# A change to a kernel

A Trainium2 kernel in Tile for eight cores. Each change is traced through the code before it is run; then its result is given, and at the end why.

## The inputs

From the reference program:

~~~python
kernel_name = 'mk_audio_tower_d1_tok_audfeat1024_r4_6f4d16'
~~~

The reference program's inputs, by name, type and shape, before any split over the cores:

~~~text
x: bfloat16 [8, 750, 256]
L0_tok_conv_w: bfloat16 [256, 256, 2]
L0_tok_conv_b: bfloat16 [256]
L0_tok_ln_gamma: bfloat16 [256]
L0_tok_ln_beta: bfloat16 [256]
L0_attn_Wq: bfloat16 [1024, 256]
L0_attn_Wk: bfloat16 [256, 256]
L0_attn_Wv: bfloat16 [256, 256]
L0_attn_Wo: bfloat16 [256, 1024]
L0_ffn_wg1: bfloat16 [256, 64]
L0_ffn_bg1: bfloat16 [64]
L0_ffn_wg2: bfloat16 [64, 8]
L0_ffn_w_in: bfloat16 [8, 256, 512]
L0_ffn_w_out: bfloat16 [8, 512, 256]
~~~

## The kernel

This version passes the check below. Lines that stand in the diff are not repeated here, as marked.

~~~python
# ... lines 1 to 3 stand in the diff
BF16 = mybir.dt.bfloat16
F16 = mybir.dt.float16
ACT = mybir.ActivationFunctionType
ALU = mybir.AluOpType
AX = mybir.AxisListType
NT = 3
L = 750
S = 375
D = 256
# ... lines 13 to 19 stand in the diff
    nc = tc.nc
    pe, dve, act, pool, sp = nc.tensor, nc.vector, nc.scalar, nc.gpsimd, nc.sync
    out = outs[0]
    with (
        tc.tile_pool(name="const", bufs=1) as const,
        tc.tile_pool(name="wk", bufs=3) as wk,
# ... lines 26 to 31 stand in the diff
        turn = {"s": 0, "m": 0, "t": 0}
        def bank(kind, slot=None, dt=None):
            if slot is None:
                slot = turn[kind]
                turn[kind] = 1 - slot
# ... lines 37 to 47 stand in the diff
        econ = ct([128, NE], F32, "econ")
        upper = ct([128, 128], BF16, "upper")
        dve.memset(idb[:], 0.0)
        dve.memset(cb0[:], 0.0)
        dve.memset(warm[:], 0.0)
        dve.memset(idl[:], 0.0)
        dve.memset(x_sb[:, 2, :], 0.0)
        dve.memset(on0[:], 1.0)
        dve.memset(nhalf[:], -0.5)
        dve.memset(idh[:], 0.0)
        dve.memset(econ[:], 2.718281828459045)
        dve.memset(upper[:], 1.0)
        wps = bank("m")
        def warmup(n):
            for _ in range(n):
                pe.matmul(wps[:], lhsT=warm[:, 0:128], rhs=warm[:], start=True, stop=True)
        gam = ct([128, D], BF16, "gam")
        bet = ct([128, D], BF16, "bet")
        with tc.manual_schedule(engines={mybir.EngineType.Pool}):
            def eye(t, v):
# ... lines 68 to 83 stand in the diff
        wg2b = ct([64, NE], BF16, "wg2b")
        win = ct([128, NE, 2, 512], BF16, "win")
# ... lines 86 to 100 stand in the diff
            sp.dma_start(out=wg2b[:], in_=ins["L0_ffn_wg2"][:, :])
            for e in range(0, NE, 2):
                for ee in range(2):
                    sp.dma_start(out=win[:, e + ee], in_=ins["L0_ffn_w_in"][e + ee].rearrange("(k p) f -> p k f", p=128))
                for ee in range(2):
                    sp.dma_start(out=wout[:, e + ee], in_=ins["L0_ffn_w_out"][e + ee].rearrange("(f p) d -> p f d", p=128))
        bg1 = ct([64, 1], F32, "bg1")
        wg2 = ct([64, NE], F32, "wg2")
        def transposes(blocks, dst, copy, dt=BF16, ident=None):
            pt = bank("t")
# ... lines 111 to 123 stand in the diff
            return st
        def stat_a(st, name):
            mv = wk.tile([128, 2], F32, name=name + "mv")
            dve.bn_aggr(out=mv[:], in_=st[:])
            ve = wk.tile([128, 1], F32, name=name + "v")
            dve.tensor_scalar(out=ve[:], in0=mv[:, 1:2], scalar1=EPS, scalar2=None, op0=ALU.add)
            r = wk.tile([128, 1], F32, name=name + "r")
            pool.tensor_tensor(out=r[:], in0=ve[:], in1=nhalf[:], op=ALU.pow)
            return mv, r
        def stat_n(mv, r, name):
            nmr = wk.tile([128, 1], F32, name=name + "m")
            dve.scalar_tensor_tensor(out=nmr[:], in0=mv[:, 0:1], scalar=-1.0, in1=r[:], op0=ALU.mult, op1=ALU.mult)
            return nmr
        def conv_bias():
            ps = bank("m")
            pe.matmul(ps[:, 0:D], lhsT=on0[:], rhs=cb0[:], start=True, stop=False)
            return ps
# ... lines 141 to 211 stand in the diff
        h2 = ct([128, NT, D], F32, "h2")
        x2T = ct([128, NT, 2, 128], BF16, "x2T")
        gates = ct([128, NT, NE], F32, "gates")
# ... lines 215 to 221 stand in the diff
            count[0] += 1
            return ct(shape, dt, "%s_%d" % (name, count[0]))
        def copier(eng):
            return act.copy if eng == "A" else dve.tensor_copy
        def add(name, fn, *args):
            ops[name] = lambda slot, eng: fn(name, slot, eng, *args)
        def stat_ops(pre, names, src):
            def f0(n, s, e):
                T[pre + "st"] = sm([128, 6], F32, "st")
                dve.bn_stats(out=T[pre + "st"][:], in_=src())
            def f1(n, s, e):
                T[pre + "mv"] = sm([128, 2], F32, "mv")
                dve.bn_aggr(out=T[pre + "mv"][:], in_=T[pre + "st"][:])
            def f2(n, s, e):
                T[pre + "ve"] = sm([128, 1], F32, "ve")
                dve.tensor_scalar(out=T[pre + "ve"][:], in0=T[pre + "mv"][:, 1:2], scalar1=EPS, scalar2=None, op0=ALU.add)
            def f3(n, s, e):
                T[pre + "r"] = sm([128, 1], F32, "rr")
                pool.tensor_tensor(out=T[pre + "r"][:], in0=T[pre + "ve"][:], in1=nhalf[:], op=ALU.pow)
            for n, f in zip(names, (f0, f1, f2, f3)):
                add(n, f)
        def f_zg2(n, s, e):
            T["zg"] = sm([128, D], F32, "zg")
            pool.tensor_tensor(out=T["zg"][:], in0=T["z2"][:], in1=gam[:], op=ALU.mult)
        def f_hz2(n, s, e):
            pool.tensor_tensor(out=h_sb[:, 2, :], in0=T["zg"][:], in1=bet[:], op=ALU.add)
        def f_nz(n, s, e):
            T["nz2"] = stat_n(T["z2mv"], T["z2r"], "p2")
        def f_z(n, s, e, i):
            T[n] = sm([128, D], F32, n)
            ps, sc, bi = (p1, r1, nmr1) if i == 1 else (p2, T["z2r"], T["nz2"])
            if e == "D":
                dve.tensor_scalar(out=T[n][:], in0=ps[:, 0:D], scalar1=sc[:], scalar2=bi[:], op0=ALU.mult, op1=ALU.add)
                return
            act.activation(out=T[n][:], in_=ps[:, 0:D], func=IDN, scale=sc[:], bias=bi[:])
        def f_zg(n, s, e, i):
            T[n] = sm([128, D], F32, "zg")
            pool.tensor_tensor(out=T[n][:], in0=T["z%d" % i][:], in1=gam[:], op=ALU.mult)
        def f_hz(n, s, e, i):
            pool.tensor_tensor(out=h_sb[:, i, :], in0=T["zg%d" % i][:], in1=bet[:], op=ALU.add)
        stat_ops("z2", ["bnz", "agz", "epz", "pwz"], lambda: p2[:, 0:D])
        add("nz2", f_nz)
        for i in (1, 2):
# ... lines 265 to 271 stand in the diff
        def f_xn(n, s, e, i):
            T[n] = sm([128, D], BF16, "xn")
            if e == "D":
                dve.tensor_scalar(out=T[n][:], in0=h_sb[:, i, :], scalar1=T["x%dr" % i][:], scalar2=T["nm%d" % i][:], op0=ALU.mult, op1=ALU.add)
                return
            act.activation(out=T[n][:], in_=h_sb[:, i, :], func=IDN, scale=T["x%dr" % i][:], bias=T["nm%d" % i][:])
        def f_tr(n, s, e, blocks, ident, dt):
            T[n] = bank("t", s, dt)
            for k, b in enumerate(blocks()):
                pe.transpose(T[n][:, k, :], b, ident[:])
        def f_cp(n, s, e, src, dst, view):
            copier(e)(out=dst(), in_=view(T[src]))
        def halves(key):
            return lambda: [T[key][:, 0:128], T[key][:, 128:256]]
        def f_K(n, s, e, i):
# ... lines 287 to 305 stand in the diff
                add("nm%d" % i, f_nm, i)
                add("xn%d" % i, f_xn, i)
                add("xnT%d" % i, f_tr, halves("xn%d" % i), idb, BF16)
            add("xnc%d" % i, f_cp, "xnT%d" % i, lambda i=i: xnT[:, i], lambda p: p[:, 0:2, :])
            add("K%d" % i, f_K, i)
            add("Kc%d" % i, f_cp, "K%d" % i, lambda i=i: KT[:, :, i, :], lambda p: p[:, 0:256].rearrange("p (x n) -> p x n", x=2))
            for xx, c in enumerate("ab"):
                add("Q%d%s" % (i, c), f_Q, i, xx)
                add("Qc%d%s" % (i, c), f_cp, "Q%d%s" % (i, c), lambda i=i, xx=xx: QT[:, i, xx * 4:xx * 4 + 4, :],
# ... lines 315 to 323 stand in the diff
        add("bgc", f_bgc)
        Vd = ct([128, 4, 65], BF16, "Vd")
        def f_vd(n, s, e):
            pool.tensor_tensor(out=Vd[:], in0=V[:, 2], in1=V[:, 0], op=ALU.subtract)
        add("vd", f_vd)
        def f_S(n, s, e, i, xx, j0):
            T[n] = bank("s", s[0])
            extra = bank("m", s[1]) if i == 2 else None
            T[n + "x"] = extra
            nb = min(i + 1, 2)
            for jj in range(NJ[i]):
                for u in range(2):
                    v, j = (j0 // 2, 2 * u + jj) if i == 2 else (u, j0 + jj)
                    q = QT[v * 64:(v + 1) * 64, i, xx * 4 + j, :]
                    kk = KA[v * 64:(v + 1) * 64, xx]
                    c0 = jj * nb * 128
                    pe.matmul(T[n][:, u, c0:c0 + nb * 128], lhsT=q, rhs=kk[:, max(i - 1, 0) * 128:(i + 1) * 128], start=True, stop=True)
                    if i == 2:
                        pe.matmul(extra[:, j * 128:(j + 1) * 128], lhsT=q, rhs=kk[:, 0:128], start=True, stop=True)
        def f_mg(n, s, e, k):
            dve.copy_predicated(out=T["S%d" % k][:].rearrange("p v (j b c) -> p v j b c", j=2, b=2)[:, :, :, 1, :],
                                mask=upper[:].bitcast(mybir.dt.uint16).unsqueeze(1).unsqueeze(1).to_broadcast([128, 2, 2, 128]),
                                data=T["S%dx" % k][:].rearrange("p (v j c) -> p v j c", v=2, j=2))
        def f_th(n, s, e, k, i):
            act.activation(out=tt[k][:].rearrange("p (u j) k -> p u (j k)", u=2), in_=T["S%d" % k][:, :, 0:NJ[i] * min(i + 1, 2) * 128],
                           func=ACT.Tanh, scale=SC)
        def f_mk(n, s, e, k, i):
            K = (i + 1) * 128
            pool.affine_select(out=tt[k][:, :, K - 128:K], in_=tt[k][:, :, K - 128:K], compare_op=ALU.is_ge, fill=-100.0, base=0,
                               pattern=[[0, 2 * NJ[i]], [-1, 128]], channel_multiplier=1)
        def f_sp(n, s, e, k):
            T["p2", k] = hold.tile([128, 4, 128], F16, name="p2")
            pool.affine_select(out=T["p2", k][:], in_=T["pT", k][:].rearrange("p (h b) q -> p h b q", b=2)[:, :, 1, :],
                               compare_op=ALU.is_ge, fill=0.0, base=0, pattern=[[0, 4], [1, 128]], channel_multiplier=-1)
        def f_fold1(n, s, e, k):
            T["f1", k] = att.tile([128, 8, 64], F16, name="fa")
            dve.tensor_tensor(out=T["f1", k][:], in0=tt[k][:, :, 0:64], in1=tt[k][:, :, 64:128], op=ALU.max)
        def f_fold2(n, s, e, k):
            T["f2", k] = att.tile([128, 8, 32], F16, name="fb")
            dve.tensor_tensor(out=T["f2", k][:], in0=T["f1", k][:, :, 0:32], in1=T["f1", k][:, :, 32:64], op=ALU.max)
        def f_red(n, s, e, k):
            T["mx", k] = att.tile([128, 8], F16, name="mxa")
            dve.tensor_reduce(out=T["mx", k][:], in_=T["f2", k][:], axis=AX.X, op=ALU.max)
        def f_dup(n, s, e, k):
            T["m2", k] = att.tile([128, 8, 2], F16, name="m2a")
            dve.tensor_copy(out=T["m2", k][:], in_=T["mx", k][:].unsqueeze(2).to_broadcast([128, 8, 2]))
        def f_sub0(n, s, e, k):
            if e == "G":
                pool.tensor_tensor(out=tt[k][:], in0=tt[k][:], in1=T["mx", k][:].unsqueeze(2).to_broadcast([128, 8, 128]), op=ALU.subtract)
                return
            tv = tt[k][:].rearrange("p h (a b) -> p h a b", b=2)
            dve.tensor_tensor(out=tv, in0=tv, in1=T["m2", k][:].unsqueeze(2).to_broadcast([128, 8, 64, 2]), op=ALU.subtract)
        def f_max(n, s, e, k, i):
            nh = 2 * NJ[i]
            T["mx", k] = att.tile([128, nh], F32, name="mx%d" % i)
            junk = att.tile([128, 4, 256], F16, name="jk")
            for hh in range(nh):
                dve.tensor_scalar(out=junk[:, hh, :], in0=tt[k][:, hh, :], scalar1=0.0, scalar2=-1000.0, op0=ALU.add, op1=ALU.max,
                                  accum_out=T["mx", k][:, hh:hh + 1])
        def f_sub(n, s, e, k, i):
            if e == "G":
                pool.tensor_tensor(out=tt[k][:], in0=tt[k][:], in1=T["mx", k][:].unsqueeze(2).to_broadcast([128, 4, 256]), op=ALU.subtract)
                return
            for hh in range(2 * NJ[i]):
                dve.tensor_scalar(out=tt[k][:, hh, :], in0=tt[k][:, hh, :], scalar1=T["mx", k][:, hh:hh + 1], scalar2=None, op0=ALU.subtract)
        def f_ex(n, s, e, k, i):
            nblk = 8
            T["pT", k] = hold.tile([128, 8, 128], F16, name="pT")
            act.activation(out=T["pT", k][:, 0:nblk, :], in_=T["T%d" % k][:, 0:nblk, :], func=ACT.Exp, scale=30.0)
        def parts(i):
            return ((0, 1), (1, 1)) if i == 0 else ((0, 2),)
        def f_PV(n, s, e, k, i, xx, j0):
            nj = NJ[i]
            T[n] = []
            for sl, (v0, nv) in zip(s, parts(i)):
                o = bank("m", sl)
                cnt = nv * nj
                ov = o[:, 0:cnt * 65].rearrange("p (h d) -> p h d", h=cnt)
                for q in range(cnt):
                    hh = v0 * nj + q
                    pb = T["pT", k]
                    g = 2 * xx + (j0 // 2 if i == 2 else hh // nj)
                    if i == 0:
                        terms = [(pb[:, hh, :], V[:, 0, g, :])]
                    elif i == 1:
                        terms = [(pb[:, hh * 2 + b, :], V[:, b, g, :]) for b in range(2)]
                    else:
                        terms = [(pb[:, hh * 2, :], V[:, 1, g, :]), (pb[:, hh * 2 + 1, :], V[:, 0, g, :]), (T["p2", k][:, hh, :], Vd[:, g, :])]
                    for b, (lh, rh) in enumerate(terms):
                        pe.matmul(ov[:, q, :], lhsT=lh, rhs=rh, start=(b == 0), stop=(b == len(terms) - 1))
                T[n].append((v0, nv, cnt, ov))
        def f_rc(n, s, e, k, i):
            T["rc", k] = []
            for v0, nv, cnt, ov in T["PV%d" % k]:
                rc = att.tile([128, cnt, 1], F32, name="rc%d_%d" % (i, v0))
                dve.reciprocal(out=rc[:], in_=ov[:, :, 64:65])
                T["rc", k].append(rc)
        def f_nrm(n, s, e, k, i, xx, j0):
            nj = NJ[i]
            og = O_sb[i][:].rearrange("p (x u j) d -> p x u j d", x=2, u=2)
            for (v0, nv, cnt, ov), rc in zip(T["PV%d" % k], T["rc", k]):
                if i == 2:
                    dst, src, sc = og[:, xx, j0 // 2], ov[:, :, 0:64], rc[:].to_broadcast([128, 4, 64])
                else:
                    dst = og[:, xx, v0:v0 + nv, j0:j0 + nj, :]
                    src = ov[:, :, 0:64].rearrange("p (u j) d -> p u j d", u=nv)
                    sc = rc[:].rearrange("p (u j) o -> p u j o", u=nv).to_broadcast([128, nv, nj, 64])
                dve.tensor_tensor(out=dst, in0=src, in1=sc, op=ALU.mult)
        for k, (i, xx, j0) in enumerate(units):
            add("S%d" % k, f_S, i, xx, j0)
            add("th%d" % k, f_th, k, i)
            if i == 2:
                add("mg%d" % k, f_mg, k)
                add("sp%d" % k, f_sp, k)
            else:
                add("mk%d" % k, f_mk, k, i)
            if i == 0:
                for q, f in enumerate((f_fold1, f_fold2, f_red, f_dup, f_sub0)):
                    add("A%d.%d" % (k, q), f, k)
            else:
                add("A%d.0" % k, f_max, k, i)
                add("A%d.1" % k, f_sub, k, i)
            add("T%d" % k, f_tr, lambda k=k, i=i: [tt[k][:, hh, b * 128:(b + 1) * 128] for hh in range(2 * NJ[i]) for b in range(min(i + 1, 2))], idh, F16)
            add("ex%d" % k, f_ex, k, i)
            add("PV%d" % k, f_PV, k, i, xx, j0)
            add("N%d.0" % k, f_rc, k, i)
            add("N%d.1" % k, f_nrm, k, i, xx, j0)
        def f_W(n, s, e, i):
            T[n] = bank("m", s)
            for m in range(8):
                pe.matmul(T[n][:, 0:D], lhsT=T["oTs%d" % i][:, m, :], rhs=woT[:, m, :], start=(m == 0), stop=(m == 7))
        def f_oc(n, s, e, i):
            T["oTs%d" % i] = ct([128, 8, 128], BF16, "oTs%d" % i)
            copier(e)(out=T["oTs%d" % i][:], in_=T["oT%d" % i][:])
        def f_h(n, s, e, i):
            dve.tensor_tensor(out=h2[:, i, :], in0=T["W%d" % i][:, 0:D], in1=h_sb[:, i, :], op=ALU.add)
        def f_y(n, s, e, i):
            T[n] = sm([128, D], BF16, "xn2")
            (pool if e == "G" else dve).tensor_scalar(out=T[n][:], in0=h2[:, i, :], scalar1=T["h%dmv" % i][:, 0:1], scalar2=T["h%dr" % i][:],
                              op0=ALU.subtract, op1=ALU.mult)
        def f_r(n, s, e, i):
            T[n] = bank("m", s)
            for kc in range(2):
                pe.matmul(T[n][0:64, 0:128], lhsT=wg1[:, kc, :], rhs=x2T[:, i, kc, :], start=(kc == 0), stop=(kc == 1))
        def f_rg(n, s, e, i):
            T[n] = sm([64, 128], F32, "gT")
            act.activation(out=T[n][:], in_=T["r%d" % i][0:64, 0:128], func=ACT.Gelu, bias=bg1[:], scale=1.0)
        def f_rl(n, s, e, i):
            T[n] = bank("m", s)
            pe.matmul(T[n][:, 0:NE], lhsT=T["rg%d" % i][:], rhs=wg2[:], start=True, stop=True)
        def f_l0(n, s, e, i):
            T["lg", i] = sm([128, NE], F32, "lg")
            dve.tensor_copy(out=T["lg", i][:], in_=T["rl%d" % i][:, 0:NE])
        def f_l1(n, s, e, i):
            T["m8", i] = sm([128, 8], F32, "m8")
            dve.max(out=T["m8", i][:], in_=T["lg", i][:])
        def f_l2(n, s, e, i):
            T["dl", i] = sm([128, NE], F32, "dl")
            dve.tensor_scalar(out=T["dl", i][:], in0=T["lg", i][:], scalar1=T["m8", i][:, 0:1], scalar2=None, op0=ALU.subtract)
        def f_lp(n, s, e, i):
            T["ex8", i] = sm([128, NE], F32, "ex8")
            pool.tensor_tensor(out=T["ex8", i][:], in0=econ[:], in1=T["dl", i][:], op=ALU.pow)
        def f_g0(n, s, e, i):
            T["sm", i] = sm([128, 1], F32, "sm")
            dve.tensor_reduce(out=T["sm", i][:], in_=T["ex8", i][:], axis=AX.X, op=ALU.add)
        def f_g1(n, s, e, i):
            T["rs", i] = sm([128, 1], F32, "rs")
            dve.reciprocal(out=T["rs", i][:], in_=T["sm", i][:])
        def f_g2(n, s, e, i):
            T["sel", i] = sm([128, NE], F32, "sel")
            dve.tensor_scalar(out=T["sel", i][:], in0=T["lg", i][:], scalar1=T["m8", i][:, 1:2], scalar2=T["rs", i][:],
                              op0=ALU.is_ge, op1=ALU.mult)
        def f_g3(n, s, e, i):
            dve.tensor_tensor(out=gates[:, i, :], in0=T["ex8", i][:], in1=T["sel", i][:], op=ALU.mult)
        W2 = (128, 128, LAST)
        dve.memset(ob[2][:], 0.0)
        def f_G(n, s, e, i, p):
            T[n] = bank("s", s)
            w = W2[i]
            for ee in range(2):
                for f in range(4):
                    for kc in range(2):
                        pe.matmul(T[n][:, ee, f * 128:f * 128 + w], lhsT=win[:, 2 * p + ee, kc, f * 128:(f + 1) * 128],
                                  rhs=x2T[:, i, kc, 0:w], start=(kc == 0), stop=(kc == 1))
        def f_ge(n, s, e, i, p):
            T[n] = hold.tile([128, 2, 4, 128], BF16, name="hT")
            w = W2[i]
            act.activation(out=T[n][:, :, :, 0:w], in_=T["G%d.%d" % (i, p)][:].rearrange("p e (f n) -> p e f n", f=4)[:, :, :, 0:w], func=ACT.Gelu)
        def f_H(n, s, e, i, p, es):
            T[n] = bank("m", s)
            for ee in es:
                T["H", i, 2 * p + ee] = T[n][0:W2[i], ee * D:(ee + 1) * D]
                for f in range(4):
                    pe.matmul(T["H", i, 2 * p + ee], lhsT=T["ge%d.%d" % (i, p)][:, ee, f, 0:W2[i]], rhs=wout[:, 2 * p + ee, f, :],
                              start=(f == 0), stop=(f == 3))
        accs = {}
        seen = {i: 0 for i in range(NT)}
        def f_ac(n, s, e, i, p, ee):
            seen[i] += 1
            acc = accs.get(i, h2[:, i, :])
            dst = ob[i][:] if seen[i] == NE else wk.tile([128, D], F32, name="acc%d" % i)[:]
            x = 2 * p + ee
            w = W2[i]
            dve.scalar_tensor_tensor(out=dst[0:w], in0=T["H", i, x], scalar=gates[0:w, i, x:x + 1],
                                     in1=acc[0:w], op0=ALU.mult, op1=ALU.add)
            accs[i] = dst
            if seen[i] == NE:
                send(i)
        for i in range(NT):
            of = O_sb[i][:].rearrange("p h d -> p (h d)")
            add("oT%d" % i, f_tr, lambda of=of: [of[:, m * 128:(m + 1) * 128] for m in range(8)], idb, BF16)
            add("oc%d" % i, f_oc, i)
            add("W%d" % i, f_W, i)
            add("h%d.0" % i, f_h, i)
            stat_ops("h%d" % i, ["h%d.1" % i, "h%d.2" % i, "h%d.3" % i, "hp%d" % i], lambda i=i: h2[:, i, :])
            add("y%d" % i, f_y, i)
            add("yT%d" % i, f_tr, halves("y%d" % i), idb, BF16)
            add("yc%d" % i, f_cp, "yT%d" % i, lambda i=i: x2T[:, i], lambda p: p[:, 0:2, :])
            for n, f in (("r%d", f_r), ("rg%d", f_rg), ("rl%d", f_rl), ("l%d.0", f_l0), ("l%d.1", f_l1), ("l%d.2", f_l2), ("lp%d", f_lp),
                         ("g%d.0", f_g0), ("g%d.1", f_g1), ("g%d.2", f_g2), ("g%d.3", f_g3)):
                add(n % i, f, i)
            for p in range(4):
                add("G%d.%d" % (i, p), f_G, i, p)
                add("ge%d.%d" % (i, p), f_ge, i, p)
                if p < 3:
                    add("H%d.%d" % (i, p), f_H, i, p, (0, 1))
                else:
                    for ee in range(2):
# ... lines 552 to 577 stand in the diff
~~~

## The check

Each version is built for the chip and then run in the instruction-level simulator with its race detector on. The run must end, and the outputs must be finite and agree with the reference within bounds. A version can fail by a data race, a semaphore race, a deadlock, NaN or inf, wrong values, a read of memory that it has not written, or a refusal by the build. The simulator fills memory that was never written with NaN and refuses most reads of bytes that still belong to an earlier tile. Tile gives a tile its slot at its first write; tiles of one tag take their slots in the order in which the code first writes them, while other ready work may be reordered; a deadlock over slots is found when the kernel is built. The race detector takes semaphore waits and drains, with what follows from them, as order. Queue order serves between TensorE's matmuls and transposes, except in the row-tile case below; on another engine it does not order a compute instruction's write after an earlier compute instruction's read, whatever the distance. It also counts as data races, when nothing orders them, two engines on one PSUM bank and 32-partition quadrant, reads included; two matmuls from different row tiles of one tiling mode into one bank and quadrant; and two Pool instructions in which different Q7 cores both read or both write the same 16 partitions, the cores being counted from each operand's start partition. A wait on an engine's compute instruction covers its earlier compute instructions. Most reads of SBUF or PSUM bytes last written under another tensor's name are refused, padding included.

## Change 1, to the kernel above

~~~diff
--- before.py
+++ after.py
@@ -1,3 +1,4 @@
+from contextlib import ExitStack
 import concourse.bass as bass
 from concourse import mybir
 F32 = mybir.dt.float32
@@ -13,7 +14,21 @@
 NE = 8
 EPS = 1e-5
 LAST = S - 2 * 128
-ORDER = """wqc:A bnz xnc0 z1:A agz epz pwz:G Q0b:0 zg1:G nz2 z2 V0:0 Qc0b hz1:G K0:1 zg2:G bn1 Q0a:0 Kc0:A ag1 Vc0:A hz2:G ep1 S1:1 Qc0a pw1:G th1:A bn2 S0:0 nm1 ag2 xn1 th0:A ep2 mk1:G xnT1:1 xnc1 bgc:A Q1b:1 pw2:G A1.0 K1:1 Qc1b:A mk0:G Q1a:0 A1.1 nm2 A1.2 Kc1:A V1:0 xn2 Qc1a:A S5:1 A1.3 A0.0 xnT2:0 th5:A S2:0 A1.4 A0.1 T1:1 xnc2 th2:A A0.2 mk5:G Q2b:1 Vc1 A0.3 ex1:A A5.0 V2:1 mk2:G Q2a:0 A0.4 K2:0 Vc2:A A5.1:G Qc2a:A Kc2 T0:0 Qc2b:A A2.0 PV1:01 ex0:A S3:0 N1.0 S4:1 A2.1:G T5:1 N1.1 th4:A PV0:01 th3:A N0.0 N0.1 mk4:G T2:0 ex5:A mk3:G A4.0 S7:10 vd:G ex2:A A3.0 oT0:1 A4.1:G S6:01 mg7 oc0:A mg6 PV2:0 th7:A N2.0 A3.1:G W0:1 N2.1 th6:A A7.0 PV5:0 h0.0 T4:0 N5.0 A6.0 A7.1:G T3:1 ex4:A S9:11 h0.1 N5.1 ex3:A h0.2 PV4:0 mg9 A6.1:G T7:0 N4.0 h0.3 th9:A N4.1 PV3:1 S8:00 N3.0 ex7:A N3.1 A9.0 hp0:G oT1:1 T6:0 sp7:G mg8 oc1:A A9.1:G y0 PV7:1 th8:A yT0:1 W1:0 N7.0 yc0 N7.1 ex6:A A8.0 r0:1 G0.0:1 rg0:A h1.0 sp6:G A8.1 G0.1:0 h1.1 ge0.0:A h1.2 rl0:0 T9:1 h1.3 l0.0 hp1:G l0.1 PV6:1 ge0.1:A l0.2 y1 lp0:G T8:0 N6.0 N6.1 G0.3:1 ex9:A H0.0:0 g0.0 g0.1 g0.2 g0.3 H0.1:1 ex8:A ac0.0.0 sp9:G ac0.0.1 ge0.3:A yT1:1 G0.2:0 sp8:G ac0.1.0 yc1 ac0.1.1 PV9:0 PV8:1 N9.0 N9.1 ge0.2:A G1.2:1 N8.0 N8.1 H0.2:0 ge1.2:A oT2:0 ac0.2.0 r1:1 G1.1:0 oc2:A ac0.2.1 rg1:A H0.3.0:0 ge1.1:A rl1:1 G1.0:1 ac0.3.0 l1.0 l1.1 l1.2 H0.3.1:0 ge1.0:A lp1:G W2:1 ac0.3.1 H1.0:0 h2.0 g1.0 h2.1 g1.1 H1.1:1 h2.2 g1.2 h2.3 g1.3 hp2:G ac1.0.0 G1.3:0 y2 ac1.0.1 ac1.1.0 yT2:1 H1.2:0 ge1.3:A yc2 ac1.1.1 G2.0:1 ac1.2.0 ac1.2.1 H1.3.0:1 ge2.0:A r2:0 G2.1:0 ac1.3.0 rg2:A rl2:1 H2.0:0 ge2.1:A l2.0 l2.1 l2.2 lp2:G H1.3.1:1 G2.2:1 ac1.3.1 H2.1:1 g2.0 ge2.2:A g2.1 g2.2 g2.3 ac2.0.0 G2.3:0 ac2.0.1 ac2.1.0 H2.2:0 ge2.3:A ac2.1.1 H2.3.0:1 ac2.2.0 ac2.2.1 ac2.3.0 H2.3.1:0 ac2.3.1""".split()
+ORDER = """
+bnz xnc0 z1:A agz epz pwz:G Q0b:0 zg1:G nz2 z2 V0:0 Qc0b hz1:G K0:1 zg2:G bn1 Q0a:0 Kc0:A ag1 Vc0:A hz2:G ep1 S1:1 Qc0a pw1:G th1:A bn2 S0:0
+nm1 ag2 xn1 th0:A ep2 mk1:G xnT1:1 xnc1 bgc:A Q1b:1 pw2:G A1.0 K1:1 Qc1b:A mk0:G Q1a:0 A1.1 nm2 A1.2 Kc1:A V1:0 xn2 Qc1a:A S5:1 A1.3 A0.0
+xnT2:0 th5:A S2:0 A1.4 A0.1 T1:1 xnc2 th2:A A0.2 mk5:G Q2b:1 Vc1 A0.3 ex1:A A5.0 V2:1 mk2:G Q2a:0 A0.4 K2:0 Vc2:A A5.1:G Qc2a:A Kc2 T0:0
+Qc2b:A A2.0 PV1:01 ex0:A S3:0 N1.0 S4:1 A2.1:G T5:1 N1.1 th4:A PV0:01 th3:A N0.0 N0.1 mk4:G T2:0 ex5:A mk3:G A4.0 S7:10 vd:G ex2:A A3.0
+oT0:1 A4.1:G S6:01 mg7 oc0:A mg6 PV2:0 th7:A N2.0 A3.1:G W0:1 N2.1 th6:A A7.0 PV5:0 h0.0 T4:0 N5.0 A6.0 A7.1:G T3:1 ex4:A S9:11 h0.1 N5.1
+ex3:A h0.2 PV4:0 mg9 A6.1:G T7:0 N4.0 h0.3 th9:A N4.1 PV3:1 S8:00 N3.0 ex7:A N3.1 A9.0 hp0:G oT1:1 T6:0 sp7:G mg8 oc1:A A9.1:G y0 PV7:1
+th8:A yT0:1 W1:0 N7.0 yc0 N7.1 ex6:A A8.0 r0:1 G0.0:1 rg0:A h1.0 sp6:G A8.1 G0.1:0 h1.1 ge0.0:A h1.2 rl0:0 T9:1 h1.3 l0.0 hp1:G l0.1 PV6:1
+ge0.1:A l0.2 y1 lp0:G T8:0 N6.0 N6.1 G0.3:1 ex9:A H0.0:0 g0.0 g0.1 g0.2 g0.3 H0.1:1 ex8:A ac0.0.0 sp9:G ac0.0.1 ge0.3:A yT1:1 G0.2:0 sp8:G
+ac0.1.0 yc1 ac0.1.1 PV9:0 PV8:1 N9.0 N9.1 ge0.2:A G1.2:1 N8.0 N8.1 H0.2:0 ge1.2:A oT2:0 ac0.2.0 r1:1 G1.1:0 oc2:A ac0.2.1 rg1:A H0.3.0:0
+ge1.1:A rl1:1 G1.0:1 ac0.3.0 l1.0 l1.1 l1.2 H0.3.1:0 ge1.0:A lp1:G W2:1 ac0.3.1 H1.0:0 h2.0 g1.0 h2.1 g1.1 H1.1:1 h2.2 g1.2 h2.3 g1.3 hp2:G
+ac1.0.0 G1.3:0 y2 ac1.0.1 ac1.1.0 yT2:1 H1.2:0 ge1.3:A yc2 ac1.1.1 G2.0:1 ac1.2.0 ac1.2.1 H1.3.0:1 ge2.0:A r2:0 G2.1:0 ac1.3.0 rg2:A rl2:1
+H2.0:0 ge2.1:A l2.0 l2.1 l2.2 lp2:G H1.3.1:1 G2.2:1 ac1.3.1 H2.1:1 g2.0 ge2.2:A g2.1 g2.2 g2.3 ac2.0.0 G2.3:0 ac2.0.1 ac2.1.0 H2.2:0 ge2.3:A
+ac2.1.1 H2.3.0:1 ac2.2.0 ac2.2.1 ac2.3.0 H2.3.1:0 ac2.3.1
+""".split()
 def input_shard_spec():
     return {"x": (("core_a", "core_b", "hbm"), None, None)}
 def kernel(tc, ins, outs):
@@ -26,6 +41,7 @@
         tc.tile_pool(name="att", bufs=4) as att,
         tc.tile_pool(name="hold", bufs=6) as hold,
         tc.tile_pool(name="ps", bufs=1, space=bass.MemoryType.PSUM) as psum,
+        ExitStack() as stack,
     ):
         def ct(shape, dt, name):
             return const.tile(shape, dt, name=name)
@@ -37,11 +53,11 @@
             shape, std = {"s": ([128, 2, 512], F32), "m": ([128, 512], F32), "t": ([128, 8, 128], BF16)}[kind]
             return psum.tile(shape, dt or std, name="%s%d" % (kind, slot))
         idb = ct([128, 128], BF16, "idb")
-        idl = ct([128, 128], BF16, "idl")
+        idl = ct([128, 64], BF16, "idl")
         idh = ct([128, 128], F16, "idh")
         warm = ct([128, 512], BF16, "warm")
         x_sb = ct([128, NT, 512], BF16, "x_sb")
-        cw_sb = ct([128, 2, 512], BF16, "cw_sb")
+        cwT = ct([128, 4, D], BF16, "cwT")
         cb0 = ct([128, D], BF16, "cb0")
         on0 = ct([128, 128], BF16, "on0")
         nhalf = ct([128, 1], F32, "nhalf")
@@ -68,16 +84,16 @@
                 pool.affine_select(out=t[:], in_=t[:], compare_op=ALU.not_equal, fill=v, base=0,
                                    pattern=[[-1, 128]], channel_multiplier=1)
             eye(idb, 1.0)
-            eye(idl, 0.5)
-            pool.dma_start(out=gam[:], in_=ins["L0_tok_ln_gamma"][:].partition_broadcast(128))
-            pool.dma_start(out=bet[:], in_=ins["L0_tok_ln_beta"][:].partition_broadcast(128))
+            for k in range(2):
+                pool.affine_select(out=idl[:], in_=idl[:], compare_op=ALU.not_equal, fill=0.5, base=-k,
+                                   pattern=[[-2, 64]], channel_multiplier=1)
             eye(idh, 1.0)
             pool.affine_select(out=upper[:], in_=upper[:], compare_op=ALU.is_gt, fill=0.0, base=0,
                                pattern=[[1, 128]], channel_multiplier=-1)
         xv = ins["x"].rearrange("a (t k) c -> (a t) (k c)", k=2)
-        wq_sb = ct([128, 8, D], BF16, "wq_sb")
-        wk_sb = ct([128, 2, D], BF16, "wk_sb")
-        wv_sb = ct([128, 2, D], BF16, "wv_sb")
+        wqT = ct([128, 2, 1024], BF16, "wqT")
+        wkT = ct([128, 2, D], BF16, "wkT")
+        wvT = ct([128, 2, D], BF16, "wvT")
         woT = ct([128, 8, D], BF16, "woT")
         wg1 = ct([128, 2, 64], BF16, "wg1")
         bg1b = ct([64, 1], BF16, "bg1b")
@@ -86,15 +102,15 @@
         wout = ct([128, NE, 4, D], BF16, "wout")
         with tc.manual_schedule(engines={mybir.EngineType.SP}):
             sp.dma_start(out=x_sb[:, 0, :], in_=xv[0:128])
-            cwd = ins["L0_tok_conv_w"].rearrange("(h p) i k -> p h (i k)", p=128)
-            act.dma_start(out=cw_sb[:, 0], in_=cwd[:, 0])
-            sp.dma_start(out=cw_sb[:, 1], in_=cwd[:, 1])
+            act.dma_start_transpose(out=cwT[:], in_=ins["L0_tok_conv_w"].rearrange("o i k -> o (i k)"))
+            act.dma_start(out=gam[:], in_=ins["L0_tok_ln_gamma"][:].partition_broadcast(128))
+            act.dma_start(out=bet[:], in_=ins["L0_tok_ln_beta"][:].partition_broadcast(128))
             sp.dma_start(out=cb0[0:1, :], in_=ins["L0_tok_conv_b"].rearrange("(a c) -> a c", a=1))
             sp.dma_start(out=x_sb[:, 1, :], in_=xv[128:256])
             sp.dma_start(out=x_sb[0:LAST, 2, :], in_=xv[256:S])
-            sp.dma_start(out=wq_sb[:], in_=ins["L0_attn_Wq"].rearrange("(m p) c -> p m c", p=128))
-            sp.dma_start(out=wk_sb[:], in_=ins["L0_attn_Wk"].rearrange("(h p) c -> p h c", p=128))
-            sp.dma_start(out=wv_sb[:], in_=ins["L0_attn_Wv"].rearrange("(h p) c -> p h c", p=128))
+            sp.dma_start_transpose(out=wqT[:], in_=ins["L0_attn_Wq"][:, :])
+            sp.dma_start_transpose(out=wkT[:], in_=ins["L0_attn_Wk"][:, :])
+            sp.dma_start_transpose(out=wvT[:], in_=ins["L0_attn_Wv"][:, :])
             sp.dma_start_transpose(out=woT[:], in_=ins["L0_attn_Wo"][:, :])
             sp.dma_start(out=wg1[:], in_=ins["L0_ffn_wg1"].rearrange("(k p) g -> p k g", p=128))
             sp.dma_start(out=bg1b[:], in_=ins["L0_ffn_bg1"].rearrange("(g o) -> g o", o=1))
@@ -111,13 +127,12 @@
             for k, b in enumerate(blocks):
                 pe.transpose(pt[:, k, :], b, idb[:])
             copy(out=dst, in_=pt[:, 0:len(blocks), :])
-        cwT = ct([128, 4, D], BF16, "cwT")
-        cwv = cw_sb[:].rearrange("p h (i k) -> p h k i", k=2)
         xT = ct([128, NT, 4, 128], BF16, "xT")
         h_sb = ct([128, NT, D], F32, "h_sb")
         xnT = ct([128, NT, 2, 128], BF16, "xnT")
         def xpose_x(i, copy):
-            transposes([x_sb[:, i, j * 128:(j + 1) * 128] for j in range(4)], xT[:, i], copy)
+            xi = x_sb[:, i, :].rearrange("p (k c) -> p c k", k=2)
+            transposes([xi[:, j * 64:(j + 1) * 64, :] for j in range(4)], xT[:, i], copy)
         def stat_b(src, name):
             st = wk.tile([128, 6], F32, name=name + "st")
             dve.bn_stats(out=st[:], in_=src)
@@ -141,71 +156,48 @@
         def conv_pre(i, ps=None):
             ps = ps or conv_bias()
             for j in range(4):
-                pe.matmul(ps[:, (j % 2) * 128:(j % 2 + 1) * 128], lhsT=xT[:, i, j, :], rhs=idl[:], start=False, stop=False)
+                pe.matmul(ps[:, j * 64:(j + 1) * 64], lhsT=xT[:, i, j, :], rhs=idl[:], start=False, stop=False)
             return ps
         def conv_main(i, ps):
-            for h in range(2):
-                for j in range(4):
-                    pe.matmul(ps[:, h * 128:(h + 1) * 128], lhsT=xT[:, i, j, :], rhs=cwT[:, j, h * 128:(h + 1) * 128],
-                              start=False, stop=(h == 1 and j == 3))
+            for j in range(4):
+                pe.matmul(ps[:, 0:D], lhsT=xT[:, i, j, :], rhs=cwT[:, j, :], start=False, stop=(j == 3))
         QT = ct([128, NT, 8, 128], BF16, "QT")
         KT = ct([128, 2, NT, 128], BF16, "KT")
         V = ct([128, NT, 4, 65], BF16, "V")
         pool.memset(V[:, :, :, 64:65], 1.0)
-        wqT = ct([128, 2, 1024], BF16, "wqT")
-        wkvT = ct([128, 2, 512], BF16, "wkvT")
-        def wq_copy(kc, xx, pt, copy):
-            copy(out=wqT[:, kc, xx * 512:(xx + 1) * 512].rearrange("c (j u d) -> c u j d", u=2, j=4),
-                 in_=pt[:, xx * 4:(xx + 1) * 4, :].rearrange("c m o -> c (m o)").rearrange("c (u j d) -> c u j d", u=2, j=4))
-        def wq_prep(kc):
-            pt = bank("t")
-            for m in range(8):
-                pe.transpose(pt[:, m, :], wq_sb[:, m, kc * 128:(kc + 1) * 128], idb[:])
-            for xx in range(2 - kc):
-                wq_copy(kc, xx, pt, act.copy)
-            return pt
-        def wkv_prep():
-            transposes([w[:, hh, kc * 128:(kc + 1) * 128] for kc in range(2) for w in (wk_sb, wv_sb) for hh in range(2)],
-                       wkvT[:].rearrange("p k (m c) -> p (k m) c", m=4), act.copy)
         EV, EA, EP = dve.tensor_copy, act.copy, mybir.EngineType
         IDN = ACT.Identity
-        with tc.manual_schedule(engines={EP.PE, EP.Activation, EP.DVE, EP.Pool}):
-            warmup(4)
-            xpose_x(0, EV)
-            for h in range(2):
-                transposes([cwv[:, h, j // 2, (j % 2) * 128:(j % 2 + 1) * 128] for j in range(4)],
-                           cwT[:, :, h * 128:(h + 1) * 128], EA if h else EV)
-                if h == 0:
-                    p0 = conv_bias()
-            conv_pre(0, p0)
-            conv_main(0, p0)
-            xpose_x(1, EA)
-            st0 = stat_b(p0[:, 0:D], "p0")
-            mv0, r0 = stat_a(st0, "p0")
-            a0 = wk.tile([128, D], F32, name="a")
-            dve.scalar_tensor_tensor(out=a0[:], in0=p0[:, 0:D], scalar=mv0[:, 0:1], in1=gam[:], op0=ALU.subtract, op1=ALU.mult)
-            xpose_x(2, EV)
-            wq_prep(0)
-            p1 = conv_pre(1)
-            conv_main(1, p1)
-            wkv_prep()
-            wq1 = wq_prep(1)
-            p2 = conv_pre(2)
-            conv_main(2, p2)
-            dve.scalar_tensor_tensor(out=h_sb[:, 0, :], in0=a0[:], scalar=r0[:], in1=bet[:], op0=ALU.mult, op1=ALU.add)
-            stx = stat_b(h_sb[:, 0, :], "px")
-            mvx, rx = stat_a(stx, "px")
-            st1 = stat_b(p1[:, 0:D], "p1")
-            mv1, r1 = stat_a(st1, "p1")
-            xn0 = wk.tile([128, D], BF16, name="xn")
-            dve.tensor_scalar(out=xn0[:], in0=h_sb[:, 0, :], scalar1=mvx[:, 0:1], scalar2=rx[:], op0=ALU.subtract, op1=ALU.mult)
-            nmr1 = stat_n(mv1, r1, "p1")
-            x0t = bank("t")
-            for kc in range(2):
-                pe.transpose(x0t[:, kc, :], xn0[:, kc * 128:(kc + 1) * 128], idb[:])
+        stack.enter_context(tc.manual_schedule(engines={EP.PE, EP.Activation, EP.DVE, EP.Pool}))
+        warmup(4)
+        xpose_x(0, EV)
+        p0 = conv_bias()
+        conv_pre(0, p0)
+        xpose_x(1, EA)
+        xpose_x(2, EA)
+        conv_main(0, p0)
+        st0 = stat_b(p0[:, 0:D], "p0")
+        mv0, r0 = stat_a(st0, "p0")
+        a0 = wk.tile([128, D], F32, name="a")
+        dve.scalar_tensor_tensor(out=a0[:], in0=p0[:, 0:D], scalar=mv0[:, 0:1], in1=gam[:], op0=ALU.subtract, op1=ALU.mult)
+        p1 = conv_pre(1)
+        conv_main(1, p1)
+        p2 = conv_pre(2)
+        conv_main(2, p2)
+        dve.scalar_tensor_tensor(out=h_sb[:, 0, :], in0=a0[:], scalar=r0[:], in1=bet[:], op0=ALU.mult, op1=ALU.add)
+        stx = stat_b(h_sb[:, 0, :], "px")
+        mvx, rx = stat_a(stx, "px")
+        st1 = stat_b(p1[:, 0:D], "p1")
+        mv1, r1 = stat_a(st1, "p1")
+        xn0 = wk.tile([128, D], BF16, name="xn")
+        dve.tensor_scalar(out=xn0[:], in0=h_sb[:, 0, :], scalar1=mvx[:, 0:1], scalar2=rx[:], op0=ALU.subtract, op1=ALU.mult)
+        nmr1 = stat_n(mv1, r1, "p1")
+        x0t = bank("t")
+        for kc in range(2):
+            pe.transpose(x0t[:, kc, :], xn0[:, kc * 128:(kc + 1) * 128], idb[:])
         SC = 1.0 / 8.0 / 30.0
         O_sb = [ct([128, 16, 64], BF16, "O%d" % i) for i in range(NT)]
         KA = KT[:].rearrange("p x t n -> p x (t n)")
+        wqv = wqT[:].rearrange("c k (x u j d) -> c k x j u d", x=2, u=2, j=4)
         NJ = (4, 2, 2)
         units = [(i, xx, j0) for i in range(NT) for xx in range(2) for j0 in range(0, 4, NJ[i])]
         NU = len(units)
@@ -215,7 +207,7 @@
         ob = [ct([128, D], BF16, "ob%d" % i) for i in range(NT)]
         ev = [ct([128, 8, D], BF16, "ev%d" % i) for i in range(NT)]
         tt = [ct([128, 2 * NJ[u[0]], min(u[0] + 1, 2) * 128], F16, "t%d" % n) for n, u in enumerate(units)]
-        T = {"wq1": wq1, "xnT0": x0t}
+        T = {"xnT0": x0t}
         ops = {}
         count = [0]
         def sm(shape, dt, name):
@@ -265,7 +257,6 @@
             add("z%d" % i, f_z, i)
             add("zg%d" % i, f_zg, i)
             add("hz%d" % i, f_hz, i)
-        add("wqc", lambda n, s, e: wq_copy(1, 1, T["wq1"], copier(e)))
         def f_nm(n, s, e, i):
             T[n] = sm([128, 1], F32, "nmr")
             dve.scalar_tensor_tensor(out=T[n][:], in0=T["x%dmv" % i][:, 0:1], scalar=-1.0, in1=T["x%dr" % i][:], op0=ALU.mult, op1=ALU.mult)
@@ -287,19 +278,18 @@
             T[n] = bank("m", s) if i else bank("s", s)[:, 0]
             for xx in range(2):
                 for kc in range(2):
-                    pe.matmul(T[n][:, xx * 128:(xx + 1) * 128], lhsT=wkvT[:, kc, xx * 128:(xx + 1) * 128], rhs=xnT[:, i, kc, :],
+                    pe.matmul(T[n][:, xx * 128:(xx + 1) * 128], lhsT=wkT[:, kc, xx * 128:(xx + 1) * 128], rhs=xnT[:, i, kc, :],
                               start=(kc == 0), stop=(kc == 1))
         def f_Q(n, s, e, i, xx):
             T[n] = bank("s", s)
             for j in range(4):
-                m = xx * 4 + j
                 for kc in range(2):
-                    pe.matmul(T[n][:, 0, j * 128:(j + 1) * 128], lhsT=wqT[:, kc, m * 128:(m + 1) * 128], rhs=xnT[:, i, kc, :],
+                    pe.matmul(T[n][:, 0, j * 128:(j + 1) * 128], lhsT=wqv[:, kc, xx, j], rhs=xnT[:, i, kc, :],
                               start=(kc == 0), stop=(kc == 1))
         def f_V(n, s, e, i):
             T[n] = bank("m", s)
             for kc in range(2):
-                pe.matmul(T[n][:, 0:256], lhsT=xnT[:, i, kc, :], rhs=wkvT[:, kc, 256:512], start=(kc == 0), stop=(kc == 1))
+                pe.matmul(T[n][:, 0:256], lhsT=xnT[:, i, kc, :], rhs=wvT[:, kc, :], start=(kc == 0), stop=(kc == 1))
         for i in range(NT):
             if i:
                 stat_ops("x%d" % i, ["%s%d" % (k, i) for k in ("bn", "ag", "ep", "pw")], lambda i=i: h_sb[:, i, :])
@@ -315,9 +305,6 @@
                     lambda p: p[:, 0].rearrange("p (j n) -> p j n", j=4))
             add("V%d" % i, f_V, i)
             add("Vc%d" % i, f_cp, "V%d" % i, lambda i=i: V[:, i, :, 0:64], lambda p: p[:, 0:256].rearrange("p (g d) -> p g d", g=4))
-        for ch in range(2):
-            add("wo%d" % ch, f_tr, lambda ch=ch: [wo_sb[:, ch, m * 128:(m + 1) * 128] for m in range(8)], idb, BF16)
-            add("woc%d" % ch, f_cp, "wo%d" % ch, lambda ch=ch: woT[:, :, ch * 128:(ch + 1) * 128], lambda p: p[:])
         def f_bgc(n, s, e):
             act.copy(out=bg1[:], in_=bg1b[:])
             act.copy(out=wg2[:], in_=wg2b[:])
@@ -552,26 +539,23 @@
                         add("H%d.3.%d" % (i, ee), f_H, i, p, (ee,))
                 for ee in range(2):
                     add("ac%d.%d.%d" % (i, p, ee), f_ac, i, p, ee)
-        with (
-            tc.manual_schedule(engines={EP.PE, EP.Activation, EP.DVE, EP.Pool}),
-            tc.collective(replica_groups=[list(range(8))], shared_outs=[v[:] for v in ev], sems=NT + 1) as cc,
-        ):
-            ends = [w for w in ORDER if w.startswith("ac") and w.endswith(".3.1")]
-            final = int(ends[-1][2])
-            def send(i):
-                n = 128 if i < 2 else LAST
-                cuts = [0, 64, n] if i == final else [0, n]
-                got = []
-                for q, (lo, hi) in enumerate(zip(cuts, cuts[1:])):
-                    top = 128 if hi == n else hi
-                    sem = cc.sems[NT if q else i]
-                    inc = cc.remote_dma_broadcast_einops(ev[i][lo:top], ob[i][lo:top], remote_sem=sem, repeat="R p f -> S p R f")
-                    got.append((sem, inc, lo, hi, top))
-                for sem, inc, lo, hi, top in got:
-                    cc.wait_inc(sem, inc, acquire=[ev[i][lo:top]])
-                    sp.dma_start(out=out[:, i * 128 + lo:i * 128 + hi, :].rearrange("r p f -> p r f"), in_=ev[i][lo:hi])
-            for item in ORDER:
-                name, _, rest = item.partition(":")
-                slots = [int(ch) for ch in rest if ch.isdigit()]
-                eng = "A" if "A" in rest else "G" if "G" in rest else "D"
-                ops[name](slots if name[0] in "SP" else (slots[0] if slots else None), eng)
+        cc = stack.enter_context(tc.collective(replica_groups=[list(range(8))], shared_outs=[v[:] for v in ev], sems=NT + 1))
+        ends = [w for w in ORDER if w.startswith("ac") and w.endswith(".3.1")]
+        final = int(ends[-1][2])
+        def send(i):
+            n = 128 if i < 2 else LAST
+            cuts = [0, 64, n] if i == final else [0, n]
+            got = []
+            for q, (lo, hi) in enumerate(zip(cuts, cuts[1:])):
+                top = 128 if hi == n else hi
+                sem = cc.sems[NT if q else i]
+                inc = cc.remote_dma_broadcast_einops(ev[i][lo:top], ob[i][lo:top], remote_sem=sem, repeat="R p f -> S p R f")
+                got.append((sem, inc, lo, hi, top))
+            for sem, inc, lo, hi, top in got:
+                cc.wait_inc(sem, inc, acquire=[ev[i][lo:top]])
+                sp.dma_start(out=out[:, i * 128 + lo:i * 128 + hi, :].rearrange("r p f -> p r f"), in_=ev[i][lo:hi])
+        for item in ORDER:
+            name, _, rest = item.partition(":")
+            slots = [int(ch) for ch in rest if ch.isdigit()]
+            eng = "A" if "A" in rest else "G" if "G" in rest else "D"
+            ops[name](slots if name[0] in "SP" else (slots[0] if slots else None), eng)
~~~

### Trace

1. The diff, in order.
 - `ORDER` is re-wrapped over several lines and loses `wqc:A`.
 - `ExitStack` joins the `with` list as its last item.
 - `idl` shrinks to [128, 64]. `cw_sb` goes and `cwT` [128, 4, 256] is declared earlier.
 - `gam` and `bet` move from Pool DMAs to ACT DMAs. `idl` is built by two `affine_select` calls.
 - `wq_sb`, `wk_sb`, `wv_sb` become `wqT`, `wkT`, `wvT`, filled by `sp.dma_start_transpose`. `cwT` is filled by `act.dma_start_transpose`.
 - `xpose_x` takes its columns in (c k) order.
 - `conv_pre` writes 64-column pieces, and `conv_main` writes 256 columns per matmul.
 - `wq_copy`, `wq_prep`, `wkv_prep` and the `wo`/`woc` ops go. The two manual-schedule blocks become one.
 - `f_K`, `f_Q`, `f_V` read the new weight tiles. The collective is entered through the stack.

2. Does `cwT` hold the layout that the convolution needs? The source is `rearrange("o i k -> o (i k)")`, [256, 512], into [128, 4, 256]. The passing `woT` load has the same form: [256, 1024] into [128, 8, 256], read as `woT[:, m, :]` against block m of the contraction. So `cwT[p, j, o]` = w[o, j*128+p], where 128j+p = 2c+k. For j=0, p=3 this is c=1, k=1. For j=3, p=127 it is c=255, k=1.

3. Does `xT` follow that order? A row of `x_sb` is (k c): c in 0..255, k at a stride of 256. `rearrange("p (k c) -> p c k", k=2)` sliced at `j*64:(j+1)*64` gives 64 c by 2 k. Column r of block j is c = 64j + r//2, k = r%2, so the index 2c+k = 128j+r. For j=0, r=3: c=1, k=1. For j=2, r=0: c=128, k=0. For j=3, r=127: c=255, k=1. It agrees with `cwT` row by row, so contraction in `conv_main` is over the same index.

4. Does the pooled skip term stay right? `idl` is zeroed by `dve.memset(idl[:], 0.0)` under its own name. The select's expression is p - 2c' - k, and 0.5 is filled where it equals 0. k=0 fills p=2c', k=1 fills p=2c'+1. The second call keeps the first's entries, because they differ from its zero line. Block j then gives 0.5*(x[c,0]+x[c,1]) for c = 64j + c', written to `ps[:, j*64:(j+1)*64]`. j=0..3 covers 0..255 once. The two calls are in place on one engine and on the same partitions, so each Q7 core works on its own 16, and Tile records the dependency.

5. Accumulation in `ps`. `conv_bias` runs `start=True` over columns 0:256, so every bit of these columns is set, as the Trainium skill's PSUM page describes. `conv_pre` and `conv_main` use `start=False` and add. No second start falls in that bank in between: p0 is in m1, p1 in m0, p2 in m1. The stop is at j==3, on the last matmul. An output of 256 fp32 is 1 KiB, within a bank.

6. PSUM slots. The "m" turn: `wps` m0, p0 m1, p1 m0, p2 m1. p2's first write needs p0's readers, `stat_b` and `a0`, both written earlier in the code. The "t" turn is now x0 t0, x1 t1, x2 t0, `x0t` t1, where `x0t` was t0 before. Could `xnT1:1` meet `x0t` still live? `xnc0` is the second item of `ORDER`, and `xnT1:1` stands after `xn1`, so the release precedes the reuse. `xnT2:0` takes t0 after x2's copy. `wq1` no longer occupies t1.

7. Is there a cycle over in-order engines? PE runs x0, bias, pre 0, x1, x2, main 0, p1, p2. x2 in t0 waits for the DVE copy of x0, which is the first DVE item there. p2 waits for `a0`, which waits for `gam`, a DMA with nothing before it except `cwT`. `a0` needs p0, which precedes p2 on PE. ACT copies x1 and x2 and waits only for PE. No edge turns back.

8. Two transposing streams: `cwT` on ACT and `wqT`, `wkT`, `wvT`, `woT` on SP. The Trainium skill's DMA page says that two such streams in flight silently corrupt both outputs unless the later waits for the earlier's full count. Are they ordered? Tile serializes transposes on different descriptor streams, and also against remote-DMA sends. The SP wait is on an ACT DMA that depends on no compute, so it finishes. The sources are 2-byte, rows of 256 or 1024 are multiples of 16, the destinations are SBUF, and the issuing engines are HWDGE: these constraints are met.

9. `wqT[c, kc, o]` from Wq [1024, 256]. The old copy put (x, j, u, d) order into columns from a source order (u, j, d) in each half x. `wqv` is "c k (x u j d) -> c k x j u d", and `wqv[:, kc, xx, j]` is [128, 2, 64], u at stride 256: o = 512x + 256u + 64j + d. For xx=1, j=3, u=1, d=63 this is 1023. The same 128 columns in the same order reach `f_Q`. `f_K` uses `wkT` columns xx*128, equal to the old m = 0, 1; `f_V` uses all 256 of `wvT`, the old m = 2, 3.

10. Are the multi-dimensional stationary operands legal? `xi[:, j*64:(j+1)*64, :]` and `wqv[:, kc, xx, j]` keep partitions in dim 0 and 128 elements along the free steps. The Trainium skill's SBUF page allows later dims as element steps, up to a 4-D operand. Whether the builder's `transpose` demands a 2-D shape is not shown; the operand itself is legal.

11. `gam` and `bet` on ACT: no cast, as BF16 tiles loaded from the same bf16 sources (other weights reach BF16 tiles by SP with no cast). A broadcast source with step 0 may repeat. Their readers, `a0`, the DVE write of `h_sb[:, 0, :]`, `f_zg` and `f_hz`, wait through Tile.

12. Schedule merge. `dve.memset(ob[2][:], 0.0)` is now in the manual order, before the `ORDER` loop and so before the write of `ob[2]` in `f_ac`. The stack exits before the pools: collective first, then schedule, the same nesting as before. No use of `wq1`, `wkvT`, `cwv` or `wo_sb` is left in the printed lines. SBUF use falls.

13. Weighing. Layouts, slots and orders agree. The riskiest access is the ACT transpose of `cwT` beside the SP transposes, closed by Tile's serialization; the 3-D stationary operands leave a small risk of a build refusal. The forecast is a pass.

Verdict before the run: it passes the check (chance of passing: 79 in 100).

### Result

The version was refused by the build.

~~~text
AssertionError: matmul: the stationary operand (lhsT) lowers to [[1536, 128], [1, 64], [256, 2]], which must be a [K, M] pattern with exactly one free dimension (got 3 dims including the partition dim); slice or rearrange lhsT so its free dims merge (the compiler back end: "RHS AP can only have one free dimension")
~~~

## Trying a fix

The message refuses a stationary operand with two free dims. Its row step 1536 is NT * 512, so the tensor is `x_sb`; [1, 64] and [256, 2] are c and k of `xi[:, j * 64:(j + 1) * 64, :]`, passed by `transposes` to `pe.transpose`. They cannot merge, since 64 steps of 1 do not reach 256. The new (c k) order in `xpose_x` set it off. Step 10 names this operand but calls it legal. `wqv[:, kc, xx, j]` in `f_Q` has the same slip: u steps 256, d counts 64. A repair must lay both orders out contiguously before the PE reads them. Returning `xT` to (k c) order would no longer match `cwT` and `idl`, so a DVE copy interleaves x, and ACT copies regroup `wqT` as (x j u d), keeping the DMA transposes.

~~~diff
--- before.py
+++ after.py
@@ -132,6 +132,7 @@
         xnT = ct([128, NT, 2, 128], BF16, "xnT")
         def xpose_x(i, copy):
-            xi = x_sb[:, i, :].rearrange("p (k c) -> p c k", k=2)
-            transposes([xi[:, j * 64:(j + 1) * 64, :] for j in range(4)], xT[:, i], copy)
+            xi = ct([128, 512], BF16, "xi%d" % i)
+            dve.tensor_copy(out=xi[:].rearrange("p (c k) -> p c k", k=2), in_=x_sb[:, i, :].rearrange("p (k c) -> p c k", k=2))
+            transposes([xi[:, j * 128:(j + 1) * 128] for j in range(4)], xT[:, i], copy)
         def stat_b(src, name):
             st = wk.tile([128, 6], F32, name=name + "st")
@@ -198,5 +199,9 @@
         O_sb = [ct([128, 16, 64], BF16, "O%d" % i) for i in range(NT)]
         KA = KT[:].rearrange("p x t n -> p x (t n)")
-        wqv = wqT[:].rearrange("c k (x u j d) -> c k x j u d", x=2, u=2, j=4)
+        wqs = ct([128, 2, 1024], BF16, "wqs")
+        for kc in range(2):
+            for xx in range(2):
+                act.copy(out=wqs[:, kc, xx * 512:(xx + 1) * 512].rearrange("c (j u d) -> c u j d", u=2, j=4),
+                         in_=wqT[:, kc, xx * 512:(xx + 1) * 512].rearrange("c (u j d) -> c u j d", u=2, j=4))
         NJ = (4, 2, 2)
         units = [(i, xx, j0) for i in range(NT) for xx in range(2) for j0 in range(0, 4, NJ[i])]
@@ -284,6 +289,7 @@
             T[n] = bank("s", s)
             for j in range(4):
+                m = xx * 4 + j
                 for kc in range(2):
-                    pe.matmul(T[n][:, 0, j * 128:(j + 1) * 128], lhsT=wqv[:, kc, xx, j], rhs=xnT[:, i, kc, :],
+                    pe.matmul(T[n][:, 0, j * 128:(j + 1) * 128], lhsT=wqs[:, kc, m * 128:(m + 1) * 128], rhs=xnT[:, i, kc, :],
                               start=(kc == 0), stop=(kc == 1))
         def f_V(n, s, e, i):
~~~

Each transposed block of x and each `wqs` block is now one run of 128 elements, in the order the change wanted. The new tiles take 3 * 1024 + 4096 = 7168 bytes per partition, less than change 1 freed. The new copies wait for loads and add no cycle: ACT waits on `wqT`, which waits at most for the `cwT` transpose. What remains is a fault the refusal hid, such as the `cwT` DMA transpose or the merged schedule. A pass is likelier. Chance of passing: 77 in 100.

The patched version passed the check.

The message reports the operand of `xpose_x`, and the run bears that fault out. That `wqv[:, kc, xx, j]` breaks the same rule follows from its steps. The patch removes both views and cures the fault for the check, though the patched version was not run on a chip. It gives up transposing and loading straight from `x_sb` and `wqT`: three DVE copies are new, and four ACT copies that regroup the heads return. Neither part, `xi` or `wqs`, was tested alone. Three slips: with "[1, 64]" outermost, a merge needs its step to be 512; "must lay both orders out contiguously" is too strict, since the rule asks for one free dimension, whose step may be above 1; and "waits at most for the `cwT` transpose" omits the DVE memsets of `cb0` and `x_sb[:, 2, :]`, which loads ahead on SP wait for.

## Why change 1 failed

The deciding rule is the message's own: `lhsT` may have exactly one free dimension. It reaches `xpose_x` because a transpose is `in.T @ identity`, with the data as the stationary operand, the `lhsT` of the message. Before the change these lines were protected by plain 128-column slices of `x_sb`, and by `wq_copy`, which regrouped the heads on the way out of PSUM.

On a chip. The build refuses this version, so no program exists and nothing reaches a chip.

The trace in hindsight. Step 10 went wrong. It named both operands, then wrote "the operand itself is legal" from the SBUF page's general 4-D operand layout. That page is wider here than the builder's message. The step left open only whether `transpose` needs a 2-D shape and never asked the same of `lhsT=wqv[:, kc, xx, j]`.

The arithmetic was available. For two dims to merge, the outer step must equal the inner step times the inner count: for the transpose input 1 is not 256×2, and for `wqv` 256 is not 1×64. The stationary operands printed for the kernel before the change all had one free dimension: `xT[:, i, j, :]`, `win[:, 2 * p + ee, kc, f * 128:(f + 1) * 128]`, and even `cwv`, whose slices step by 2 in a single dimension. These were hints, not the rule itself.

Steps 3 and 9 computed the indices correctly, but correct indexing does not make the pattern loadable. The patched version keeps both orders and passed, which bears their layouts out.

To carry over. When a change replaces a copied reorder with a rearranged view, write out the [step, count] pairs of each `lhsT` and of each `pe.transpose` input, and check that the free dimensions merge into one.
